# Vision transformer block with convolution, attention, and shared plus routed experts

A Trainium2 kernel in raw Bass, and a series of changes to it. Each change is traced through the code, then its result is given.

The kernel runs a depthwise convolution, layer norms and attention over 16 token tiles, then a shared feed-forward network and eight routed experts with CAP = 640 slots each. PE multiplies values split into float32r high and low parts, ACT applies SiLU and evacuates PSUM, DVE gates the products and updates rows, and Pool computes low parts and scatter-adds the expert rows. The queues are ordered by hand-placed semaphores; among them s_u, s_mul, s_hi and s_lo follow the up products, and s_d and s_ye follow the down tiles. Weights are split for one job while another is in use: `raw_a`, `raw_b` and `raw_2` are loaded by SP, and `wa`, `wb_hi`, `wb_lo` and `w2s` have two slots each. The two `down` banks alternate, and the head start FREE = 2, which the thresholds account for, lets the first two tiles pass.

## The inputs

The reference program's inputs, by name, type and shape:

~~~text
x: float32 [16, 128, 192, 1]
L0_tok_dw_w: float32 [192, 1, 7, 1]
L0_tok_pw_w: float32 [192, 192]
L0_tok_pw_b: float32 [192]
L0_tok_ln_g: float32 [192]
L0_tok_ln_b: float32 [192]
L0_attn_W_attn: float32 [192, 576]
L0_attn_b_attn: float32 [576]
L0_attn_W_proj: float32 [192, 192]
L0_attn_b_proj: float32 [192]
L0_ffn_Wr: float32 [192, 8]
L0_ffn_w1: float32 [8, 192, 768]
L0_ffn_w3: float32 [8, 192, 768]
L0_ffn_w2: float32 [8, 768, 192]
L0_ffn_s1: float32 [192, 768]
L0_ffn_s3: float32 [192, 768]
L0_ffn_s2: float32 [768, 192]
~~~

## The kernel

This version passes the check below. Parts that the changes do not touch are left out, as marked.

~~~python
from contextlib import ExitStack
import concourse.bass as bass
from concourse import mybir
ALU = mybir.AluOpType
ACT = mybir.ActivationFunctionType
AX = mybir.AxisListType
F32 = mybir.dt.float32
F32R = mybir.dt.float32r
BF16 = mybir.dt.bfloat16
I32 = mybir.dt.int32
RADD = bass.bass_isa.ReduceOp.add
NB, L, D = 16, 128, 192
N = NB * L
DC = 96
DA, DB = 128, D - 128
DW = D + DB
HI_A, HI_LO_B, LO_A = range(3)
TAPS = 7
NH, HS = 12, 16
HG = 3
NG = NH // HG
NE, INNER = 8, 768
IC = INNER // 128
RW = DW + NE + 1
CAP = (N * 2 * 5 // 4) // NE
CT = CAP // 128
HALF = CAP // 2
GT = 4
GN = GT * L
NEG = -1.0e30
ACTIVE = range(-4, NB + 2)
FIRST, LAST = 2, 11
BITS = 30
class Tile:
    def __init__(self, const, reg=None):
        self.const, self.reg = const, reg
    def __add__(self, k):
        return Tile(self.const + k, self.reg)
    @property
    def v(self):
        return self.const if self.reg is None else self.reg * 2 + self.const
    @property
    def pair(self):
        return self.const // 2 if self.reg is None else self.reg + self.const // 2
    @property
    def parity(self):
        return self.const % 2
    def inside(self):
        return self.reg is not None or 0 <= self.const < NB
    def after(self, k):
        return self.reg is not None or self.const >= k
def vit_tower(nc, xT, dw, pwT, pw_b, ln_g, ln_b, wqkv, b_attn, wproj, b_proj, wr, w13, w2,
              s13, s2, out):
    with ExitStack() as ctx:
        def sb(name, shape, dt=F32, scope=ctx):
            return scope.enter_context(nc.sbuf_tensor(name, shape, dt))
        def ps(name, shape, dt=F32):
            return ctx.enter_context(nc.psum_tensor(name, shape, dt))
        def sem(name):
            return ctx.enter_context(nc.semaphore(name))
        slots_in = nc.dram_tensor("slots_in", [NE * CAP + 2 * N, RW], F32).ap()
        acc = nc.dram_tensor("acc", [1 + N + 2 * CAP, D], F32).ap()
# ... lines 63 to 67 left out
        H = sb("H", [128, NB, D])
# ... lines 69 to 74 left out
        RT = [rt[:, i] for i in range(8)]
        RS = [sb(f"rs{i}", [128, NB]) for i in range(4)]
# ... lines 77 to 86 left out
        dst_i = sb("dst_i", [128, 2, NB], I32)
        spare = sb("spare", [128, 2, CT])
        unused = sb("unused", [128, CT])
        wslot = sb("wslot", [128, 2, CT])
        row_i = sb("row_i", [128, 2, CT], I32)
        segm = sb("segm", [128, NE, NB])
        raw_a = sb("raw_a", [128, 2, INNER])
        raw_b = sb("raw_b", [128, 2, INNER])
        raw_2 = sb("raw_2", [128, IC, D])
        wa = sb("wa", [128, 2, 2, 2, INNER], F32R)
        wb_hi = sb("wb_hi", [128, 2, 2, INNER], F32R)
        wb_lo = sb("wb_lo", [DB, 2, 2, INNER], F32R)
        w2s = sb("w2s", [128, 2, IC, 2, D], F32R)
        ctx_a = ExitStack()
        def sa(name, shape, dt=F32):
            return sb(name, shape, dt, ctx_a)
        xb = sa("xb", [DC, 2, 2, L + TAPS - 1])
        dw_sb = sa("dw_sb", [DC, 2, TAPS])
        cv = sa("cv", [DC + 1, 2, 2, L])
        pw_sb = sa("pw_sb", [DC + 1, 2, D])
        g_bc = sa("g_bc", [128, D])
        b_bc = sa("b_bc", [128, D])
        bproj_bc = sa("bproj_bc", [128, D])
        wqkv_sb = sa("wqkv_sb", [DC + 1, 2, 3 * D])
        wproj_sb = sa("wproj_sb", [128, HG, D])
# ... lines 112 to 142 left out
        G = sb("G", [128, 2, IC, CAP], F32R)
# ... lines 144 to 209 left out
        s_sw = sem("s_sw")
        s_xg = [sem("s_xg0"), sem("s_xg1")]
        s_u = sem("s_u")
        s_silu = sem("s_silu")
        s_mul = sem("s_mul")
        s_d = sem("s_d")
        s_ye = sem("s_ye")
        s_xt = sem("s_xt")
        s_xte = sem("s_xte")
        s_xhi = sem("s_xhi")
        s_add = [sem("s_add0"), sem("s_add1")]
        s_info = sem("s_info")
        s_sh = sem("s_sh")
        s_y1 = sem("s_y1")
        s_unused = sem("s_unused")
        s_wt = sem("s_wt")
        s_base = sem("s_base")
        s_out = sem("s_out")
        N_ZERO = -(-NE * CAP * RW // 128 // (2 * CT * D))
        N_WA = 6
        FREE = 2
        ADDED = 16 * CT
        SH = NB // GT
        POOL_LO = 2
        HI_AT = 3
        PIECES = 11
        U_E0, D_E0 = SH * IC, SH * GT
        def search_at(grp, chunk=None, tile=None):
            if grp == 0:
                return tile is not None or chunk >= 2
            return grp == 1 and (chunk is not None or tile == 0)
        def steps(eng, body):
            for i in ACTIVE:
                if i < FIRST or i > LAST:
                    body(Tile(i))
                elif i == FIRST:
                    with eng.Fori(0, (LAST - FIRST + 1) // 2) as r:
                        body(Tile(FIRST, r))
                        body(Tile(FIRST + 1, r))
        block = ctx.enter_context(nc.Block())
        @block.sync
        def _(sp):
            def load_x(b):
                if b.after(2):
                    sp.wait_ge(s_conv, b.v * 14 - 14)
                sp.dma_start(xb[:, b.parity, :, :], xT[:, :, bass.ds(b.v, 1), :].rearrange(
                    "p c o n -> p c (o n)")).then_inc(s_x[b.parity], 16)
            load_x(Tile(0))
            sp.dma_start(dw_sb[:], dw).then_inc(s_wa, 16)
# ... lines 259 to 268 left out
            for half in (wr_raw[0:DB, 1], wr_raw[DB:128, 1]):
                sp.dma_start(half, wr[DA:D]).then_inc(s_sw, 16)
            def load_w(gate_up, w_down, hi=None, low=None):
                if low is not None:
                    sp.wait_ge(s_hiw, hi)
                    sp.wait_ge(s_low, low(4))
                sp.dma_start(raw_a[:], gate_up[0:DA]).then_inc(s_raw[0], 16)
# ... lines 276 to 279 left out
                if low is not None:
                    sp.wait_ge(s_low, low(PIECES))
                sp.dma_start(raw_2[:], w_down).then_inc(s_raw[2], 16)
            load_w(s13, s2)
            for b in range(2, NB):
                load_x(Tile(b))
            def load_expert(e):
                load_w(w13[bass.ds(e.v, 1)].rearrange("o p w n -> p (o w) n"),
                       w2[bass.ds(e.v, 1)].rearrange("o p c n -> p (o c) n"),
                       e.v * 3 + 3, lambda n: e.v * PIECES + n)
# ... lines 290 to 299 left out
            for grp in range(SH):
                sp.wait_ge(s_ye, GT * (grp + 1) + FREE)
                sp.dma_start(acc[1 + grp * GN:1 + (grp + 1) * GN, :].rearrange("(t p) d -> p t d", p=128),
                             H[:, grp * GT:(grp + 1) * GT, :]).then_inc(s_base, 16)
            def load_xg(e):
                sp.dma_start(xg[:, e.parity], slots_in[bass.ds(e.v * CAP, CAP), :].rearrange(
                    "(t p) d -> p t d", p=128)).then_inc(s_xg[e.parity], 16)
            sp.wait_ge(s_scat, 16 * 2 * NB)
            load_xg(Tile(0))
            load_xg(Tile(1))
            def expert(e):
                sp.wait_ge(s_xt, e.v * CT + CT)
                sp.wait_ge(s_info, e.v * 3 + 3)
                load_xg(e + 2)
                load_expert(e + 2)
# ... lines 315 to 322 left out
        def _(pool):
# ... lines 324 to 360 left out
            def rsqrt(n, eps, done, b, stats):
                pool.wait_ge(s_l3 if n == 2 else s_ln, stats)
                g.tensor_tensor(ve[:, n], mv[:, n, 1:2], eps[:], ALU.add).then_inc(done, 1)
                pool.wait_ge(done, b.v * 2 + 1)
                g.tensor_tensor(rstd[:, n], ve[:, n], mhalf[:], ALU.pow).then_inc(done, 1)
            def split_lo(job, par, n):
                m, k = (n // 4, n % 4) if n < 8 else (2, n - 8)
                half, cols = k // 2, slice(k % 2 * (INNER // 2), (k % 2 + 1) * (INNER // 2))
                if m == 0:
                    lo, raw, hi = wa[:, par, 1, half, cols], raw_a[:, half, cols], wa[:, par, 0, half, cols]
                elif m == 1:
                    lo, raw, hi = wb_lo[:, par, half, cols], raw_b[0:DB, half, cols], wb_hi[0:DB, par, half, cols]
                else:
                    pair = slice(2 * k, 2 * k + 2)
                    lo, raw, hi = w2s[:, par, pair, 1], raw_2[:, pair], w2s[:, par, pair, 0]
                pool.wait_ge(s_hiw, job * 3 + (m + 1))
                g.tensor_tensor(lo, raw, hi.bitcast(F32), ALU.subtract).then_inc(s_low, 1)
            def g_lo(u, par, c, c0, n):
                pool.wait_ge(s_hi, u + 1)
                g.tensor_tensor(G[:, 1, c, c0:c0 + n], gf[:, par, 0:n], G[:, 0, c, c0:c0 + n].bitcast(F32),
                                ALU.subtract).then_inc(s_lo, 1)
            def norm(b, k):
                pool.wait_ge(s_rinv, b.v * NG + (k + 1))
                g.tensor_tensor(probs[:, k], probs[:, k],
                                rinv[:, HG * k:HG * (k + 1)].unsqueeze(2).to_broadcast([128, HG, L]),
                                ALU.mult).then_inc(s_norm, 1)
            def step(i):
                b = i
# ... lines 389 to 397 left out
                if n.inside():
                    rsqrt(1, eps2, s_r2, n, n.v * 7 + 6)
                    pool.wait_ge(s_relu, n.v + 1)
                    g.tensor_tensor(H[:, bass.ds(n.v, 1)].rearrange("p o d -> p (o d)"), h1[:], bproj_bc[:],
                                    ALU.add).then_inc(s_h1b, 1)
                m = i + -1
                if m.inside():
# ... lines 405 to 410 left out
            for p in range(2):
                pool.dma_start(acc[1 + N + p * CAP:1 + N + (p + 1) * CAP, :].rearrange("(t p) d -> p t d", p=128),
                               ys[:, p]).then_inc(s_add[p], 16)
            done = 0
            def all_sums():
                nonlocal done
                done += 1
                pool.wait_ge(s_cnt, done)
                g.partition_all_reduce(tot[:].rearrange("p k e -> p (k e)"), cnt[:].rearrange("p k e -> p (k e)"),
                                       128, RADD).then_inc(s_tot, 1)
# ... lines 421 to 439 left out
            def rows_ready(e, t):
                if t == 0:
                    before = e.pair if e.parity == 0 else e.pair + 1
                    pool.wait_ge(s_add[1 - e.parity], before * ADDED + 16)
                pool.wait_ge(s_ye, e.v * CT + (D_E0 + t + 1 + FREE))
            def add_rows(e, t):
                pool.indirect_dma_start(acc, bass.IndirectOffsetOnAxis(ap=row_i[:, e.parity, t:t + 1], axis=0),
                                        ys[:, e.parity, t, :], None, compute_op=ALU.add,
                                        ).then_inc(s_add[e.parity], 16)
            def expert(e, more):
                for c in range(IC):
                    g_lo(e.v * (2 * IC) + (U_E0 + IC + c), c % 2, c, HALF, HALF)
                    if c >= 1 and more:
                        split_lo(e.v + 2, e.parity, c - 1)
                if more:
                    split_lo(e.v + 2, e.parity, IC - 1)
                for t in range(CT):
                    rows_ready(e, t)
                    if more:
                        split_lo(e.v + 2, e.parity, IC + t)
                    add_rows(e, t)
            pool.wait_ge(s_base, 16 * SH)
            with pool.Fori(0, NE // 2 - 1) as r:
                expert(Tile(0, r), True)
                expert(Tile(1, r), True)
            expert(Tile(NE - 2), True)
            expert(Tile(NE - 1), False)
        @block.scalar
        def _(act):
            s = nc.scalar
            def exp(b, k):
                act.wait_ge(s_max, b.v * NG + (k + 1))
                if b.after(1):
                    act.wait_ge(s_ptm, b.v * NG + (k + 1 - NG))
                for h in range(HG):
                    c = HG * k + h
                    last = s.activation(probs[:, k, h], bank_s[k][:, h * L:(h + 1) * L], ACT.Exp,
                                        bias=nmax[:, c:c + 1], accum_out=rsum[:, c:c + 1])
                last.then_inc(s_exp, 1)
            def evac_qv(b):
                act.wait_ge(s_qvm, b.v + 1)
                if b.after(1):
                    act.wait_ge(s_s, b.v * NG)
                s.activation(qT[:].rearrange("p c n -> p (c n)"), bank_qv[0:DC, 0:2 * L], ACT.Copy,
                             scale=float(HS) ** -0.5).then_inc(s_qv, 1)
                if b.after(2):
                    act.wait_ge(s_pv, b.v - 1)
                s.activation(vs[:, b.parity, :, 0:HS], bank_qv[:, 2 * L:2 * L + D].rearrange(
                    "p (h d) -> p h d", h=NH), ACT.Copy).then_inc(s_qv, 1)
            def relu(b):
                act.wait_ge(s_ln, b.v * 7 + 4)
                if b.after(1):
                    act.wait_ge(s_h1b, b.v)
                s.activation(h1[:], un[:], ACT.Relu).then_inc(s_relu, 1)
            def evac_pt(b, k):
                act.wait_ge(s_ptm, b.v * NG + (k + 1))
                if b.after(1):
                    act.wait_ge(s_pv, b.v)
                s.activation(pT[:, HG * k:HG * (k + 1)].rearrange("p h n -> p (h n)"),
                             bank_s[k][:, 0:HG * L], ACT.Copy).then_inc(s_pt, 1)
            def evac_o(b):
                act.wait_ge(s_pv, b.v + 1)
                if b.after(1):
                    act.wait_ge(s_proj, b.v)
                s.activation(oT[:].rearrange("p h n -> p (h n)"), bank_o[:, 0:HG * L], ACT.Copy).then_inc(s_o, 1)
            def evac_t2(b):
                act.wait_ge(s_t2, b.v + 1)
                s.activation(xs[:, HI_A:HI_LO_B + 1, bass.ds(b.v * L, L)],
                             bank_k[:, 0:2 * L].rearrange("p (c n) -> p c n", c=2), ACT.Copy).then_inc(s_xn2t, 1)
            def copy_rows(b):
                act.wait_ge(s_l3, b.v * 5 + 5)
                s.activation(H[:, bass.ds(b.v, 1)].rearrange("p o d -> p (o d)"), hrow[:], ACT.Copy)
                s.activation(xn2[:, bass.ds(b.v, 1), 0:DW].rearrange("p o d -> p (o d)"), xn2s[:], ACT.Copy).then_inc(s_hc, 1)
            def evac_t1(b):
                act.wait_ge(s_t1, b.v + 1)
                if b.after(1):
                    act.wait_ge(s_qvm, b.v)
                s.activation(xnT[0:DC].rearrange("p c n -> p (c n)"), bank_qv[0:DC, 0:2 * L],
                             ACT.Copy).then_inc(s_xnt, 1)
            def step(i):
                if i.inside():
# ... lines 521 to 530 left out
                if (i + 2).inside():
                    relu(i + 2)
                if i.inside():
                    for k in range(NG):
                        evac_pt(i, k)
                    evac_o(i)
                if (i + -1).inside():
                    copy_rows(i + -1)
                if i.reg is None and i.const == 0:
                    split_hi(0)
            def split_hi(job, par=0, n=None):
                for k, (hi, raw) in enumerate(((wa[:, par, 0], raw_a[:]), (wb_hi[:, par], raw_b[:]),
                                               (w2s[:, par, :, 0], raw_2[:]))):
                    if n is None or k == n:
                        loads = 32 if k == 1 else 16
                        act.wait_ge(s_raw[k], job * loads + loads)
                        s.activation(hi, raw, ACT.Copy).then_inc(s_hiw, 1)
            act.wait_ge(s_cd, 4)
            steps(act, step)
            for k in range(N // 512):
                act.wait_ge(s_lg, k + 1)
                s.activation(lgT[:, 512 * k:512 * (k + 1)], up_a[k % 2][0:NE, 0:512], ACT.Copy).then_inc(s_lgc, 1)
            act.wait_ge(s_rt, 2)
            s.activation(RT[1][:], RT[1][:], ACT.Exp).then_inc(s_rex, 1)
            def silu(u, u_par, n):
                act.wait_ge(s_u, u + 1)
                act.wait_ge(s_mul, u + 1)
                s.activation(sg[:, u_par, 0:n], up_a[u_par][:, 0:n], ACT.Silu).then_inc(s_silu, 1)
# ... lines 559 to 565 left out
            def expert(e, more):
                for hf in range(2):
                    for c in range(IC):
                        silu(e.v * (2 * IC) + (U_E0 + hf * IC + c), c % 2, HALF)
                        if hf == 0 and c == 3 and more:
                            act.wait_ge(s_d, e.v * CT + D_E0)
                        if HI_AT <= hf * IC + c < HI_AT + 3 and more:
                            split_hi(e.v + 2, e.parity, hf * IC + c - HI_AT)
                for t in range(CT):
                    if t == 0:
                        act.wait_ge(s_add[e.parity], e.pair * ADDED + 16)
                        act.wait_ge(s_info, e.v * 3 + 3)
                    act.wait_ge(s_d, e.v * CT + (D_E0 + t + 1))
                    s.activation(ys[:, e.parity, t, :], down[(e.const * CT + t) % 2][:, 0:D],
                                 ACT.Copy, scale=wslot[:, e.parity, t:t + 1]).then_inc(s_y1, 1)
            act.wait_ge(s_zero, 16 * N_ZERO)
            for p in range(2):
                act.wait_ge(s_add[p], 16)
            with act.Fori(0, NE // 2 - 1) as r:
                expert(Tile(0, r), True)
                expert(Tile(1, r), True)
            expert(Tile(NE - 2), True)
            expert(Tile(NE - 1), False)
        @block.tensor
        def _(pe):
            mm = nc.tensor.matmul
            def rows(c):
                return slice(0, DC + c)
            def pointwise(b):
                pe.wait_ge(s_conv, b.v * 14 + 14)
                if b.after(1):
                    pe.wait_ge(s_ln, b.v * 7 - 4)
                for c in range(2):
                    last = mm(bank_y[:, 0:D], cv[rows(c), b.parity, c], pw_sb[rows(c), c], start=c == 0, stop=c == 1)
                last.then_inc(s_y, 1)
            def turn_xn(b):
                pe.wait_ge(s_ln, b.v * 7 + 7)
                if b.after(1):
                    pe.wait_ge(s_qv, b.v * 2)
                for c in range(2):
                    last = nc.tensor.transpose(bank_qv[0:DC, c * L:(c + 1) * L], xn[:, c * DC:(c + 1) * DC], ident[:])
                last.then_inc(s_t1, 1)
            def qkv(b):
                pe.wait_ge(s_xnt, b.v + 1)
# ... lines 610 to 613 left out
                for m in range(2):
                    for c in range(2):
                        last = mm(bank_k[0:DC, m * L:(m + 1) * L], wqkv_sb[rows(c), c, D + m * DC:D + (m + 1) * DC],
                                  xnT[rows(c), c], start=c == 0, stop=c == 1)
                last.then_inc(s_k, 1)
                for m in range(2):
                    for c in range(2):
                        mm(bank_qv[0:DC, m * L:(m + 1) * L], wqkv_sb[rows(c), c, m * DC:(m + 1) * DC],
                           xnT[rows(c), c], start=c == 0, stop=c == 1)
                for c in range(2):
                    last = mm(bank_qv[:, 2 * L:2 * L + D], xnT[rows(c), c], wqkv_sb[rows(c), c, 2 * D:3 * D],
                              start=c == 0, stop=c == 1)
                last.then_inc(s_qvm, 1)
            def scores(b, banks):
                if banks[0] == 0:
                    pe.wait_ge(s_qv, b.v * 2 + 1)
                    pe.wait_ge(s_kbd, b.v * 2 + 2)
                for k in banks:
# ... lines 632 to 636 left out
                    mm(bank_s[k][:, 0:HG * L], identb[:], causal[:].rearrange("p h n -> p (h n)"),
                       start=False, stop=True).then_inc(s_s, 1)
            def turn_p(b):
                for k in range(NG):
                    pe.wait_ge(s_norm, b.v * NG + (k + 1))
                    for h in range(HG):
                        last = nc.tensor.transpose(bank_s[k][:, h * L:(h + 1) * L], probs[:, k, h], ident[:])
                    last.then_inc(s_ptm, 1)
            def pv(b):
                pe.wait_ge(s_qv, b.v * 2 + 2)
                pe.wait_ge(s_pt, b.v * NG + NG)
                if b.after(1):
                    pe.wait_ge(s_l3, b.v * 5 - 4)
                for h in range(NH):
                    j, q = h // 4, h % 4
                    last = mm(bank_o[32 * q:32 * q + 32, j * L:(j + 1) * L], vs[:, b.parity, h], pT[:, h],
                              start=True, stop=True)
                last.then_inc(s_pv, 1)
            def project(b):
                pe.wait_ge(s_o, b.v + 1)
                for j in range(HG):
                    last = mm(bank_o[:, 0:D], oT[:, j], wproj_sb[:, j], start=j == 0, stop=j == HG - 1)
                last.then_inc(s_proj, 1)
            def turn_xn2(b):
                pe.wait_ge(s_l3, b.v * 5 + 5)
                if b.reg is not None or b.const + 2 < NB:
                    pe.wait_ge(s_kbd, b.v * 2 + 6)
                if b.after(1):
                    pe.wait_ge(s_xlo, b.v * 2)
                for c in range(2):
                    last = nc.tensor.transpose(bank_k[:, c * L:(c + 1) * L], xn2s[:, c * DA:(c + 1) * DA], ident[:])
                last.then_inc(s_t2, 1)
            def step(i):
                if i.inside():
# ... lines 671 to 691 left out
            def split_product(bank, w, x):
                hi_a, lo_a, hi_b, lo_b = w
                mm(bank, hi_a, x(HI_A), start=True, stop=False)
                mm(bank, hi_a, x(LO_A), start=False, stop=False)
                mm(bank, lo_a, x(HI_A), start=False, stop=False)
                mm(bank, hi_b, x(HI_LO_B), start=False, stop=False)
                return mm(bank, lo_b, x(HI_LO_B, DB), start=False, stop=True)
            def tokens(c0):
                return lambda part, rows=128: xs[0:rows, part, bass.ds(c0, GN)]
# ... lines 701 to 708 left out
            for t in range(NB):
                last = nc.tensor.transpose(turn[0][:, t * NE:(t + 1) * NE], lgT[:, t * L:(t + 1) * L], ident[0:NE, 0:NE])
            last.then_inc(s_lgt, 1)
            def up(u, par, w, c, x, n):
                cs = slice(c * 128, (c + 1) * 128)
                pe.wait_ge(s_mul, u + 1)
                for k, bank in enumerate((up_a, up_b)):
                    last = split_product(bank[par][:, 0:n], (wa[:, w, 0, k, cs], wa[:, w, 1, k, cs],
                                                             wb_hi[:, w, k, cs], wb_lo[:, w, k, cs]), x)
                last.then_inc(s_u, 1)
            def down_tile(d, par, u_done, c0, w):
                pe.wait_ge(s_lo, u_done + FREE)
                pe.wait_ge(s_ye, d + 1)
                for c in range(IC):
                    hi, lo = G[:, 0, c, c0:c0 + 128], G[:, 1, c, c0:c0 + 128]
                    mm(down[par][:, 0:2 * D], hi, w2s[:, w, c].rearrange("p h d -> p (h d)"), start=c == 0,
                       stop=False)
                    last = mm(down[par][:, 0:D], lo, w2s[:, w, c, 0], start=False, stop=c == IC - 1)
                last.then_inc(s_d, 1)
            def ranks(n):
                pe.wait_ge(s_pre, 2 * n + 1)
                m = RT[4 + n]
                mm(turn[1][:, 0:NB * NE], tri[:], m[:].rearrange("p t e -> p (t e)"), start=True, stop=True)
                mm(turn[1][:, 128:128 + NB * NE], ones[:], m[:].rearrange("p t e -> p (t e)"),
                   start=True, stop=True).then_inc(s_lgt, 1)
            def shared(grp, counts=False):
                for c in range(IC):
                    up(grp * IC + c, c % 2, 0, c, tokens(grp * GN), GN)
                    if counts and c % 2 == 0 and c < 4:
                        ranks(c // 2)
                for t in range(GT):
                    down_tile(grp * GT + t, t % 2, grp * IC + IC, t * 128, 0)
            pe.wait_ge(s_low, PIECES)
            with pe.Fori(0, POOL_LO) as grp:
                shared(grp)
            for grp in range(POOL_LO, SH):
                shared(grp, grp == POOL_LO)
            def turn_slots(e, t):
                if t == 0:
                    pe.wait_ge(s_xg[e.parity], e.pair * 16 + 16)
                if e.reg is not None or e.const * CT + t >= 2:
                    pe.wait_ge(s_xte, e.v * CT + (t - 1))
                for c in range(2):
                    last = nc.tensor.transpose(turn[(e.const * CT + t) % 2][:, c * 128:(c + 1) * 128],
                                               xg[:, e.parity, t, c * DA:(c + 1) * DA], ident[:])
                last.then_inc(s_xt, 1)
            def expert(e, more):
                p, w = e.parity, (e + 1).parity
                pe.wait_ge(s_low, e.v * PIECES + (PIECES + 8))
                pe.wait_ge(s_xte, e.v * CT + CT)
                for hf in range(2):
                    for c in range(IC):
                        up(e.v * (2 * IC) + (U_E0 + hf * IC + c), c % 2, w, c,
                           lambda part, rows=128: xgs[0:rows, p, part, hf * HALF:(hf + 1) * HALF], HALF)
                        if hf == 1 and c < CT and more:
                            turn_slots(e + 1, c)
                pe.wait_ge(s_low, e.v * PIECES + 2 * PIECES)
                for t in range(CT):
                    u_done = U_E0 + (IC if (t + 1) * 128 <= HALF else 2 * IC)
                    down_tile(e.v * CT + (D_E0 + t), (e.const * CT + t) % 2, e.v * (2 * IC) + u_done, t * 128, w)
# ... lines 769 to 776 left out
        def _(dve):
# ... lines 778 to 790 left out
            def conv(b, part):
                taps = [range(0, 2), range(2, 4), range(4, 6), range(6, 7)][part]
                if part == 0:
                    dve.wait_ge(s_x[b.parity], b.pair * 16 + 16)
                    if b.after(2):
                        dve.wait_ge(s_y, b.v - 1)
                for k in taps:
                    for c in range(2):
                        acc, src = cv[0:DC, b.parity, c], xb[:, b.parity, c, k:k + L]
                        if k == 0:
                            v.tensor_scalar(acc, src, dw_sb[:, c, k:k + 1], None, ALU.mult).then_inc(s_conv, 1)
                        else:
                            dve.wait_ge(s_conv, b.v * 14 + (2 * k + c - 1))
                            v.scalar_tensor_tensor(acc, src, dw_sb[:, c, k:k + 1], acc, ALU.mult,
                                                   ALU.add).then_inc(s_conv, 1)
            def maxima(b, k):
                dve.wait_ge(s_s, b.v * NG + (k + 1))
                v.tensor_reduce(nmax[:, HG * k:HG * (k + 1)], bank_s[k][:, 0:HG * L].rearrange(
                    "p (h n) -> p h n", h=HG), AX.X, ALU.max, negate=True).then_inc(s_max, 1)
            def inverse(b, k):
                dve.wait_ge(s_exp, b.v * NG + (k + 1))
                if b.after(1):
                    dve.wait_ge(s_norm, b.v * NG + (k + 1 - NG))
                v.reciprocal(rinv[:, HG * k:HG * (k + 1)], rsum[:, HG * k:HG * (k + 1)]).then_inc(s_rinv, 1)
            def keys(b, m):
                if m == 0:
                    dve.wait_ge(s_k, b.v + 1)
                    if b.after(1):
                        dve.wait_ge(s_s, b.v * NG)
                v.tensor_tensor(kbd[:, m], bank_k[0:DC, m * L:(m + 1) * L].unsqueeze(1).to_broadcast([DC, 6, L]),
                                headmask[:].unsqueeze(2).to_broadcast([DC, 6, L]), ALU.mult).then_inc(s_kbd, 1)
            def ln1_stats(b):
                dve.wait_ge(s_y, b.v + 1)
                v.bn_stats(st[:, 0], bank_y[:, 0:D]).then_inc(s_ln, 1)
                dve.wait_ge(s_ln, b.v * 7 + 1)
                if b.after(1):
                    dve.wait_ge(s_r1, b.v * 2)
                v.memset(carry[:, 0:1], 0.0)
                v.bn_aggr(mv[:, 0], st[:, 0]).then_inc(s_ln, 1)
                dve.wait_ge(s_ln, b.v * 7 + 2)
            def ln1_apply(b):
                v.scalar_tensor_tensor(tn[:], bank_y[:, 0:D], mv[:, 0, 0:1], g_bc[:], ALU.subtract,
                                       ALU.mult).then_inc(s_ln, 1)
                dve.wait_ge(s_ln, b.v * 7 + 3)
                dve.wait_ge(s_r1, b.v * 2 + 2)
                if b.after(1):
                    dve.wait_ge(s_relu, b.v)
                v.scalar_tensor_tensor(un[:], tn[:], rstd[:, 0], b_bc[:], ALU.mult, ALU.add).then_inc(s_ln, 1)
            def ln2_stats(b):
                dve.wait_ge(s_relu, b.v + 1)
                v.bn_stats(st[:, 1], h1[:]).then_inc(s_ln, 1)
                dve.wait_ge(s_ln, b.v * 7 + 5)
                if b.after(1):
                    dve.wait_ge(s_r2, b.v * 2)
                v.memset(carry[:, 1:2], 0.0)
                v.bn_aggr(mv[:, 1], st[:, 1]).then_inc(s_ln, 1)
                dve.wait_ge(s_ln, b.v * 7 + 6)
            def ln2_apply(b):
                dve.wait_ge(s_r2, b.v * 2 + 2)
                if b.after(1):
                    dve.wait_ge(s_t1, b.v)
                v.tensor_scalar(xn[:], h1[:], mv[:, 1, 0:1], rstd[:, 1], ALU.subtract, ALU.mult).then_inc(s_ln, 1)
            def split_wr():
                dve.wait_ge(s_sw, 48)
                dve.wait_ge(s_wrs, 1)
                v.tensor_copy(wr_sp[:, 0:2, 0:NE], wr_raw[:]).then_inc(s_wrs, 2)
                dve.wait_ge(s_wrs, 3)
                v.tensor_tensor(wr_sp[:, 2:4, 0:NE], wr_raw[:], wr_sp[:, 0:2, 0:NE].bitcast(F32),
                                ALU.subtract).then_inc(s_wrs, 2)
            def lo_rows(b):
                cols = bass.ds(b.v * L, L)
                dve.wait_ge(s_xn2t, b.v + 1)
                v.tensor_tensor(xs[:, LO_A, cols], bank_k[:, 0:L], xs[:, HI_A, cols].bitcast(F32),
                                ALU.subtract).then_inc(s_xlo, 1)
                v.tensor_tensor(xs[DB:128, HI_LO_B, cols], bank_k[DB:128, L:2 * L],
                                xs[DB:128, HI_LO_B, cols].bitcast(F32), ALU.subtract).then_inc(s_xlo, 1)
# ... lines 867 to 878 left out
            def ln3_apply(b):
                dve.wait_ge(s_l3, b.v * 5 + 3)
                dve.wait_ge(s_r3, b.v * 2 + 2)
                if b.after(1):
                    dve.wait_ge(s_t2, b.v)
                for cols, src in ((slice(0, D), slice(0, D)), (slice(D, DW), slice(DA, D))):
                    v.tensor_scalar(xn2s[:, cols], hrow[:, src], mv[:, 2, 0:1], rstd[:, 2], ALU.subtract,
                                    ALU.mult).then_inc(s_l3, 1)
            def taps(x, parts):
                if x.inside():
                    for part in parts:
                        conv(x, part)
# ... lines 891 to 929 left out
            dve.wait_ge(s_hc, NB)
            v.memset(ys[:].rearrange("p e t d -> p (e t d)"), 0.0).then_inc(s_zf, 1)
            chain = [0]
            def link(ins, k=1):
                chain[0] += 1
                ins.then_inc(s_rt, 1)
                dve.wait_ge(s_rt, chain[0])
            def wide(ap):
                return ap.unsqueeze(2).to_broadcast([128, NB, NE])
# ... lines 939 to 947 left out
            def best(j):
                link(v.tensor_reduce(RS[j][:], RT[0][:], AX.X, ALU.max))
                link(v.tensor_tensor(RT[1][:], RT[0][:], wide(RS[j][:]), ALU.is_equal))
                link(v.tensor_tensor(RT[1][:], RT[1][:], edesc[:], ALU.mult))
                link(v.tensor_reduce(RS[2][:], RT[1][:], AX.X, ALU.max))
                link(v.tensor_tensor(oh[:, j], edesc[:], wide(RS[2][:]), ALU.is_equal))
            def first_choice():
                best(0)
                link(v.scalar_tensor_tensor(RT[0][:].rearrange("p t e -> p (t e)"),
                                            oh[:, 0].rearrange("p t e -> p (t e)"), -2.0,
                                            RT[0][:].rearrange("p t e -> p (t e)"), ALU.mult, ALU.add))
# ... lines 959 to 972 left out
            def over(ap):
                return ap.unsqueeze(1).to_broadcast([128, NB, NE])
            def search_count():
# ... lines 976 to 985 left out
                dve.wait_ge(s_thr, w + 3)
                v.tensor_reduce(cnt[:], above[:].rearrange("p k t e -> p k e t"), AX.X, ALU.add).then_inc(s_cnt, 1)
            def search_take():
                k = len(searched) - 1
# ... lines 990 to 996 left out
            searched = []
            def gated(u, par, c, c0, n, lo=False):
                dve.wait_ge(s_silu, u + 1)
                dve.wait_ge(s_lo, u + 1)
                v.tensor_tensor(gf[:, par, 0:n], sg[:, par, 0:n], up_b[par][:, 0:n], ALU.mult).then_inc(s_mul, 1)
                dve.wait_ge(s_mul, u + (FREE + 1))
                v.tensor_copy(G[:, 0, c, c0:c0 + n], gf[:, par, 0:n]).then_inc(s_hi, 1)
                if lo:
                    dve.wait_ge(s_hi, u + 1)
                    dve.wait_ge(s_lo, u + FREE)
                    v.tensor_tensor(G[:, 1, c, c0:c0 + n], gf[:, par, 0:n], G[:, 0, c, c0:c0 + n].bitcast(F32),
                                    ALU.subtract).then_inc(s_lo, 1)
            def add_shared(d, par, tile):
                dve.wait_ge(s_d, d + 1)
                row = H[:, tile]
                v.tensor_tensor(row, down[par][:, 0:D], row, ALU.add).then_inc(s_sh, 1)
                dve.wait_ge(s_sh, d + 1)
                v.tensor_tensor(row, down[par][:, D:2 * D], row, ALU.add).then_inc(s_ye, 1)
            def masks():
                t = thr[:].bitcast(F32)
                link(v.tensor_tensor(RT[3][:], score[:], over(t), ALU.is_gt))
                link(v.tensor_reduce(cnt[:, 0], RT[3][:].rearrange("p t e -> p e t"), AX.X, ALU.add))
                v.sem_inc(s_cnt, 1)
                v.tensor_tensor(RT[4][:], score[:], over(t), ALU.is_equal).then_inc(s_pre, 1)
            def ranks(n, mask, res):
                dve.wait_ge(s_lgt, 2 + n)
                by_e = "p t e -> p e t"
                all_p = turn[1][:, 128:128 + NB * NE].rearrange("p (t e) -> p e t", e=NE)
                tr = RT[6][:].rearrange("p t e -> p (t e)").rearrange("p (e t) -> p e t", e=NE)
                flat = "p e t -> p (e t)"
                link(v.tensor_copy(tr, all_p))
                sc = RT[7][:].rearrange("p t e -> p (t e)")
                link(v.tensor_tensor_scan(sc, segm[:].rearrange(flat), tr.rearrange(flat), 0.0, ALU.mult, ALU.add))
                link(v.tensor_tensor(sc, sc, tr.rearrange(flat), ALU.subtract))
                link(v.tensor_tensor(res, turn[1][:, 0:NB * NE].rearrange("p (t e) -> p t e", e=NE),
                                     sc.rearrange("p (e t) -> p t e", e=NE), ALU.add))
            def keep():
                ranks(0, RT[4], RT[1][:])
                dve.wait_ge(s_tot, BITS // 2 + 1)
                link(v.tensor_tensor(RT[1][:], RT[1][:], over(tot[:, 0]), ALU.add))
                link(v.tensor_scalar(RT[1][:], RT[1][:], float(CAP), None, ALU.is_lt))
                link(v.tensor_tensor(RT[1][:], RT[1][:], RT[4][:], ALU.mult))
                link(v.tensor_tensor(RT[5][:], RT[1][:], RT[3][:], ALU.add))
                v.sem_inc(s_pre, 2)
            def slots():
                ranks(1, RT[5], RT[1][:])
                link(v.tensor_tensor(RT[1][:], RT[1][:], ebase[:], ALU.add))
# ... lines 1044 to 1083 left out
            def slot_info(e):
                p = e.parity
                dve.wait_ge(s_xg[p], e.pair * 16 + 16)
                dve.wait_ge(s_add[p], e.pair * ADDED + 16)
                v.tensor_copy(wslot[:, p], xg[:, p, :, bass.ds(e.v + DW, 1)].rearrange(
                    "p t o -> p (t o)")).then_inc(s_info, 1)
                v.tensor_scalar(unused[:], xg[:, p, :, RW - 1], 0.0, None, ALU.is_equal).then_inc(s_info, 1)
                dve.wait_ge(s_info, e.v * 3 + 2)
                v.tensor_tensor(unused[:], unused[:], spare[:, p], ALU.mult).then_inc(s_unused, 1)
                dve.wait_ge(s_unused, e.v + 1)
                v.tensor_tensor(row_i[:, p], unused[:], xg[:, p, :, RW - 1], ALU.add).then_inc(s_info, 1)
            def turned(e, t):
                p, cols = e.parity, slice(t * 128, (t + 1) * 128)
                bank = turn[(e.const * CT + t) % 2]
                dve.wait_ge(s_xt, e.v * CT + (t + 1))
                v.tensor_copy(xgs[:, p, HI_A:HI_LO_B + 1, cols],
                              bank[:, 0:256].rearrange("p (c n) -> p c n", c=2)).then_inc(s_xhi, 1)
                dve.wait_ge(s_xhi, e.v * CT + (t + 1))
                v.tensor_tensor(xgs[:, p, LO_A, cols], bank[:, 0:128], xgs[:, p, HI_A, cols].bitcast(F32), ALU.subtract)
                v.tensor_tensor(xgs[DB:128, p, HI_LO_B, cols], bank[DB:128, 128:256],
                                xgs[DB:128, p, HI_LO_B, cols].bitcast(F32), ALU.subtract).then_inc(s_xte, 1)
            def expert(e, more):
                for hf in range(2):
                    for c in range(IC):
                        gated(e.v * (2 * IC) + (U_E0 + hf * IC + c), c % 2, c, hf * HALF, HALF, lo=hf == 0)
                        if hf == 1 and c < CT and more:
                            if c == 0:
                                slot_info(e + 1)
                            turned(e + 1, c)
                for t in range(CT):
                    row = ys[:, e.parity, t, :]
                    dve.wait_ge(s_y1, e.v * CT + (t + 1))
                    v.scalar_tensor_tensor(row, down[(e.const * CT + t) % 2][:, D:2 * D],
                                           wslot[:, e.parity, t:t + 1], row, ALU.mult, ALU.add).then_inc(s_ye, 1)
            slot_info(Tile(0))
            for t in range(CT):
                turned(Tile(0), t)
            with dve.Fori(0, NE // 2 - 1) as r:
                expert(Tile(0, r), True)
                expert(Tile(1, r), True)
            expert(Tile(NE - 2), True)
            expert(Tile(NE - 1), False)
_OUT = (NB, L, D)
def kernel(x, L0_tok_dw_w, L0_tok_pw_w, L0_tok_pw_b, L0_tok_ln_g, L0_tok_ln_b, L0_attn_W_attn,
           L0_attn_b_attn, L0_attn_W_proj, L0_attn_b_proj, L0_ffn_Wr, L0_ffn_w1, L0_ffn_w3, L0_ffn_w2,
           L0_ffn_s1, L0_ffn_s3, L0_ffn_s2):
# ... lines 1130 to 1132 left out
    def chunks(w):
        w = np.asarray(w)
        return np.ascontiguousarray(np.moveaxis(w.reshape(w.shape[:-2] + (2, DC, w.shape[-1])), -3, -2))
    def inner(w):
        w = np.asarray(w)
        return np.ascontiguousarray(np.moveaxis(w.reshape(w.shape[:-2] + (IC, 128, w.shape[-1])), -3, -2))
# ... lines 1139 to 1160 left out
    ins = [nc.dram_tensor(n, a.shape, mybir.dt.from_np(a.dtype), kind="ExternalInput").ap() for n, a in arrays.items()]
    out = nc.dram_tensor("out", _OUT, F32, kind="ExternalOutput").ap()
# ... lines 1163 to 1166 left out
~~~

## The check

Each version is built for the chip and then run in the instruction-level simulator with its race detector on. The run must end, and the outputs must be finite and agree with the reference within bounds. A version can fail by a data race (a PSUM bank conflict among them), a semaphore race, a deadlock, NaN or inf, wrong values, a read of memory that it has not written, or a refusal by the build. The simulator fills memory that was never written with NaN and refuses most reads of bytes that still belong to an earlier tile.

## Change 1, to the kernel above

This one passes the check and is taken as given; a later change starts from it.

~~~diff
--- before.py
+++ after.py
@@ -1008,10 +1008,8 @@
                                     ALU.subtract).then_inc(s_lo, 1)
             def add_shared(d, par, tile):
                 dve.wait_ge(s_d, d + 1)
-                row = H[:, tile]
-                v.tensor_tensor(row, down[par][:, 0:D], row, ALU.add).then_inc(s_sh, 1)
-                dve.wait_ge(s_sh, d + 1)
-                v.tensor_tensor(row, down[par][:, D:2 * D], row, ALU.add).then_inc(s_ye, 1)
+                row = H[:, bass.ds(tile, 1)].rearrange("p o d -> p (o d)")
+                v.tensor_tensor(row, down[par][:, 0:D], row, ALU.add).then_inc(s_ye, 1)
             def masks():
                 t = thr[:].bitcast(F32)
                 link(v.tensor_tensor(RT[3][:], score[:], over(t), ALU.is_gt))
~~~

## Change 2, on top of change 1

~~~diff
--- before.py
+++ after.py
@@ -96,7 +96,7 @@
         wa = sb("wa", [128, 2, 2, 2, INNER], F32R)
         wb_hi = sb("wb_hi", [128, 2, 2, INNER], F32R)
         wb_lo = sb("wb_lo", [DB, 2, 2, INNER], F32R)
-        w2s = sb("w2s", [128, 2, IC, 2, D], F32R)
+        w2s = sb("w2s", [128, 2, 2, IC, D], F32R)
         ctx_a = ExitStack()
         def sa(name, shape, dt=F32):
             return sb(name, shape, dt, ctx_a)
@@ -219,8 +219,6 @@
         s_xhi = sem("s_xhi")
         s_add = [sem("s_add0"), sem("s_add1")]
         s_info = sem("s_info")
-        s_sh = sem("s_sh")
-        s_y1 = sem("s_y1")
         s_unused = sem("s_unused")
         s_wt = sem("s_wt")
         s_base = sem("s_base")
@@ -372,7 +370,7 @@
                     lo, raw, hi = wb_lo[:, par, half, cols], raw_b[0:DB, half, cols], wb_hi[0:DB, par, half, cols]
                 else:
                     pair = slice(2 * k, 2 * k + 2)
-                    lo, raw, hi = w2s[:, par, pair, 1], raw_2[:, pair], w2s[:, par, pair, 0]
+                    lo, raw, hi = w2s[:, par, 1, pair], raw_2[:, pair], w2s[:, par, 0, pair]
                 pool.wait_ge(s_hiw, job * 3 + (m + 1))
                 g.tensor_tensor(lo, raw, hi.bitcast(F32), ALU.subtract).then_inc(s_low, 1)
             def g_lo(u, par, c, c0, n):
@@ -540,7 +538,7 @@
                     split_hi(0)
             def split_hi(job, par=0, n=None):
                 for k, (hi, raw) in enumerate(((wa[:, par, 0], raw_a[:]), (wb_hi[:, par], raw_b[:]),
-                                               (w2s[:, par, :, 0], raw_2[:]))):
+                                               (w2s[:, par, 0], raw_2[:]))):
                     if n is None or k == n:
                         loads = 32 if k == 1 else 16
                         act.wait_ge(s_raw[k], job * loads + loads)
@@ -577,7 +575,7 @@
                         act.wait_ge(s_info, e.v * 3 + 3)
                     act.wait_ge(s_d, e.v * CT + (D_E0 + t + 1))
                     s.activation(ys[:, e.parity, t, :], down[(e.const * CT + t) % 2][:, 0:D],
-                                 ACT.Copy, scale=wslot[:, e.parity, t:t + 1]).then_inc(s_y1, 1)
+                                 ACT.Copy, scale=wslot[:, e.parity, t:t + 1]).then_inc(s_ye, 1)
             act.wait_ge(s_zero, 16 * N_ZERO)
             for p in range(2):
                 act.wait_ge(s_add[p], 16)
@@ -721,9 +719,9 @@
                 pe.wait_ge(s_ye, d + 1)
                 for c in range(IC):
                     hi, lo = G[:, 0, c, c0:c0 + 128], G[:, 1, c, c0:c0 + 128]
-                    mm(down[par][:, 0:2 * D], hi, w2s[:, w, c].rearrange("p h d -> p (h d)"), start=c == 0,
-                       stop=False)
-                    last = mm(down[par][:, 0:D], lo, w2s[:, w, c, 0], start=False, stop=c == IC - 1)
+                    mm(down[par][:, 0:D], hi, w2s[:, w, 0, c], start=c == 0, stop=False)
+                    mm(down[par][:, 0:D], hi, w2s[:, w, 1, c], start=False, stop=False)
+                    last = mm(down[par][:, 0:D], lo, w2s[:, w, 0, c], start=False, stop=c == IC - 1)
                 last.then_inc(s_d, 1)
             def ranks(n):
                 pe.wait_ge(s_pre, 2 * n + 1)
@@ -1108,11 +1106,6 @@
                             if c == 0:
                                 slot_info(e + 1)
                             turned(e + 1, c)
-                for t in range(CT):
-                    row = ys[:, e.parity, t, :]
-                    dve.wait_ge(s_y1, e.v * CT + (t + 1))
-                    v.scalar_tensor_tensor(row, down[(e.const * CT + t) % 2][:, D:2 * D],
-                                           wslot[:, e.parity, t:t + 1], row, ALU.mult, ALU.add).then_inc(s_ye, 1)
             slot_info(Tile(0))
             for t in range(CT):
                 turned(Tile(0), t)
~~~

The change reorders w2s, has down_tile sum all three products in columns 0:D, drops the DVE update of ys, and has the ACT write of ys increment s_ye. Two things are to be checked: whether s_ye, incremented by add_shared and then by ACT, reaches each threshold only after the awaited access, and whether all w2s slices agree and the three matmuls form one accumulation group.

`add_shared` waits on `s_d` and increments `s_ye` once per shared tile, 16 times. ACT then waits on `s_d` at `e.v * CT + (D_E0 + t + 1)` and increments `s_ye` once per expert tile. Before expert 0, PE waits for `s_xte` at 5, raised by `turned(Tile(0), t)`; from there on DVE calls no `add_shared`, and the Trainium skill's PSUM page makes its queue strict FIFO, so the counts cannot mix. `down_tile` awaits `d + 1`: with FREE = 2, tile d - 2 has left that bank. `rows_ready` awaits two more: ACT's write of tile d, now the last to that row. The deleted DVE wait also guarded `G`; the next expert's `gated` still waits on `s_silu`, behind ACT's five evacuations.

`split_hi` fills `w2s[:, par, 0]`, shaped [128, 6, 192] like `raw_2`; `split_lo` subtracts that half into `w2s[:, par, 1, pair]`. `down_tile` issues 18 consecutive matmuls on `0:D`, 768 bytes of a bank; only the first has `start`, only the last `stop`. All three products land in the columns read.

Verdict: it passes the check.

Result: the version passed the check.

## Change 3, to the kernel above

~~~diff
--- before.py
+++ after.py
@@ -233,6 +233,7 @@
         POOL_LO = 2
         HI_AT = 3
         PIECES = 11
+        EARLY = 3
         U_E0, D_E0 = SH * IC, SH * GT
         def search_at(grp, chunk=None, tile=None):
             if grp == 0:
@@ -449,14 +450,15 @@
             def expert(e, more):
                 for c in range(IC):
                     g_lo(e.v * (2 * IC) + (U_E0 + IC + c), c % 2, c, HALF, HALF)
-                    if c >= 1 and more:
+                    if 1 <= c <= EARLY and more:
                         split_lo(e.v + 2, e.parity, c - 1)
                 if more:
-                    split_lo(e.v + 2, e.parity, IC - 1)
+                    for n in range(EARLY, PIECES - CT):
+                        split_lo(e.v + 2, e.parity, n)
                 for t in range(CT):
                     rows_ready(e, t)
                     if more:
-                        split_lo(e.v + 2, e.parity, IC + t)
+                        split_lo(e.v + 2, e.parity, PIECES - CT + t)
                     add_rows(e, t)
             pool.wait_ge(s_base, 16 * SH)
             with pool.Fori(0, NE // 2 - 1) as r:
~~~

The change makes the Pool expert interleave only the first EARLY split_lo pieces with g_lo and issue the others up to PIECES - CT after that loop. Two things are to be checked: whether each piece is still issued exactly once and in order, so that s_low counts keep their meaning, and whether no wait before the moved pieces depends on the s_low increments they make.

With IC = 6, CT = 5 and PIECES = 11, the loop issues pieces 0, 1 and 2 at c = 1, 2 and 3. `range(EARLY, PIECES - CT)` then gives 3, 4 and 5, and `PIECES - CT + t` gives 6 to 10. The version it starts from issued 0 to 4 in the loop, 5 after it and `IC + t`, also 6 to 10. Each piece still comes once, in the same order on the Pool queue, so every `s_low` value names the same piece.

Only piece 3 moves, behind `g_lo` at c = 5. That call waits on `s_hi`, which comes from `gated`, `silu` and `up` of expert e. PE's `expert` awaits `s_low` at `e.v * PIECES + 2 * PIECES` and no higher, which is all of job e + 1; the piece moved belongs to job e + 2. SP does wait for job e + 2, in `load_expert(e + 2)`, but `load_xg(e + 2)` is already issued there and the weights it fetches belong to job e + 3. No wait leads back to the moved piece.

Verdict: it passes the check.

Result: the version passed the check.

## Change 4, on top of change 3

~~~diff
--- before.py
+++ after.py
@@ -579,7 +579,7 @@
                         act.wait_ge(s_info, e.v * 3 + 3)
                     act.wait_ge(s_d, e.v * CT + (D_E0 + t + 1))
                     s.activation(ys[:, e.parity, t, :], down[(e.const * CT + t) % 2][:, 0:D],
-                                 ACT.Copy, scale=wslot[:, e.parity, t:t + 1]).then_inc(s_y1, 1)
+                                 ACT.Copy, scale=wslot[:, e.parity, t:t + 1]).then_inc(s_ye, 1)
             act.wait_ge(s_zero, 16 * N_ZERO)
             for p in range(2):
                 act.wait_ge(s_add[p], 16)
~~~

The change makes the ACT write of ys in expert increment s_ye in place of s_y1. Two things are to be checked: whether every wait on s_y1 in the DVE expert is still met by some increment, and whether the s_ye counts awaited in rows_ready and down_tile are reached only after the DVE has read columns D:2D of down and updated ys.

In DVE's `expert`, `dve.wait_ge(s_y1, e.v * CT + (t + 1))` counts exactly one increment per ACT write of `ys`, and this ACT line supplied it. After the edit it raises `s_ye`, so `s_y1` stays at 0 and DVE stops at expert 0, t = 0, waiting for 1.

`s_ye` stands at 18 after the shared tiles and now climbs on ACT's writes alone, so PE finishes all five down tiles of expert 0 and enters expert 1. DVE has run `gated` for u = 0 to 35, leaving `s_mul` at 36 + FREE = 38. `up` passes u = 36 and 37, then needs 39 at u = 38 and parks. ACT parks in `silu` on `s_u` for that u. Pool's `g_lo` at u = 42 needs `s_hi` at 43 against 36. SP needs `s_hiw` at 12, but `split_hi(3)` lies behind the parked `silu`. Only DVE could release them.

The early `s_ye` also frees the bank and the row before columns `D:2 * D` are added, but DVE's wait stands before that read, so it stops first.

Verdict: it deadlocks.

Result: the version deadlocked.

~~~text
DeadlockException: Deadlock detected!
simulate(): machine quiescent with 27 timeline(s) still parked — deadlock:
  core 0 I-1762: parked on SemWait { wait: SyncWait { sync_type: semaphore, id: 160, ant_name: Some("s_u"), wait_mode: sem_ge_reg, wait_value: None, wait_reg: Some("Activation_tmp_1759") }, receive_overhead_ns: 4 }
  core 0 I-3482: parked on DeviceAcquire { device: Engine { engine: PE, component: WAIT_STAGE }, role: OTHER, parts: DeviceParts { mask: 65535, mode: 0 } }
  core 0 I-3482: parked on SemWait { wait: SyncWait { sync_type: semaphore, id: 162, ant_name: Some("s_mul"), wait_mode: sem_ge_reg, wait_value: None, wait_reg: Some("PE_tmp_3479") }, receive_overhead_ns: 29 }
  core 0 I-3483: parked on DeviceAcquire { device: Engine { engine: PE, component: WAIT_STAGE }, role: OTHER, parts: DeviceParts { mask: 65535, mode: 0 } }
[cut]
~~~
